# A change to a kernel

A Trainium2 kernel in raw Bass. Each change is traced through the code before it is run; then its result is given, and at the end why.

## The inputs

From the reference program:

~~~python
kernel_name = 'mk_gnn_resnorm_d2_gnn_r8_d2e7c8'
~~~

The reference program's inputs, by name, type and shape:

~~~text
x: float32 [6250, 64]
src: int32 [206250]
dst: int32 [206250]
edge_attr_64: float32 [206250, 64]
L0_gnn_W_l1: float32 [64, 128]
L0_gnn_b_l1: float32 [128]
L0_gnn_W_r1: float32 [64, 128]
L0_gnn_W_l2: float32 [128, 128]
L0_gnn_b_l2: float32 [128]
L0_gnn_W_r2: float32 [128, 128]
L0_gnn_W_out: float32 [128, 64]
L0_gnn_b_out: float32 [64]
L1_gnn_u: float32 [256, 64]
L1_gnn_W1a: float32 [128, 64]
L1_gnn_b1a: float32 [64]
L1_gnn_W1b: float32 [64, 64]
L1_gnn_b1b: float32 [64]
L1_gnn_W2a: float32 [192, 64]
L1_gnn_b2a: float32 [64]
L1_gnn_W2b: float32 [64, 64]
L1_gnn_b2b: float32 [64]
~~~

## The kernel

This version passes the check below. Parts that the changes do not touch are left out, as marked.

~~~python
from contextlib import ExitStack
import math
import concourse.bass as bass
from concourse import mybir
F32 = mybir.dt.float32
BF16 = mybir.dt.bfloat16
FP16 = mybir.dt.float16
I32 = mybir.dt.int32
I16 = mybir.dt.int16
ALU = mybir.AluOpType
ACT = mybir.ActivationFunctionType
AX_X = mybir.AxisListType.X
P = 128
N = 6250
E = 206250
F = 64
# ... lines 17 to 21 left out
SRC_BLOCKS = -(-N // P)
# ... lines 23 to 36 left out
SB_GROUPS = 56
# ... lines 38 to 46 left out
SETS = 2
# ... lines 48 to 51 left out
EG = 1024
EJ = EG // P
# ... lines 54 to 57 left out
DEEP = 6
RG = 5
NR = 8
# ... lines 61 to 64 left out
PWIN = 192
UT = 4
PRING = 4
BEFORE = 3 * (NSB - 1) + 3 - PG
UNIT_RING = 3
# ... lines 70 to 79 left out
def cell_runs(tiles):
    cuts = [0] + [b for b in range(1, NCELL) if tiles[b] != tiles[b - 1]] + [NCELL]
    runs = list(zip(cuts, cuts[1:]))
    return runs + [(NCELL, NCELL + 1)]
CELL_TILES = [cell_tiles(r) for r in range(NR)]
TILE_CELL = [b for tiles in CELL_TILES for b, n in enumerate(tiles) for _ in range(n)]
NTILES = len(TILE_CELL)
# ... lines 87 to 120 left out
assert sum(len(k) for k in SLOT_STEPS) == STEPS and sum(len(u) for u in UNIT_LOADS) == UNITS
assert FIN_ROOT + 5 < NEGC and step_slot(STEPS - 1) < LAST_STEP
assert SETS * CH == SBW and SB_GROUPS % SLOTS == SLOTS // 2
def build(nc, x, src, dst, edge_attr, Wl1, bl1, Wr1, Wl2, bl2, Wr2, Wout, bout,
          u, W1a, b1a, W1b, b1b, W2a, b2a, W2b, b2b, out):
    def dram(name, shape, dt):
        return nc.dram_tensor(name, shape, dt, kind="Internal").ap()
# ... lines 128 to 135 left out
    sorted_d = dram("sorted_edges", [NTILES * P + PRING * EG, F + 2], F32)
    with ExitStack() as ctx:
        def sb(name, shape, dt):
            return ctx.enter_context(nc.sbuf_tensor(name, shape, dt))
# ... lines 140 to 145 left out
        ar1 = sb("arena1", [P, 3 * SRC_BLOCKS * H // 2 + 2 * NCH * H + NCH * F], F32)
# ... lines 147 to 183 left out
        ident = sb("ident", [P, P], F32)
# ... lines 185 to 197 left out
        flag_i = sb("flag_i", [1, 2], I32)
# ... lines 199 to 206 left out
        Wedge = sb("Wedge", [P, 2 * F], F32)
# ... lines 208 to 218 left out
        base_i = sb("base_i", [1, NEG], I32)
# ... lines 220 to 225 left out
        src_i = over(0, EPP, I32)
        dst_i = over(4 * EPP, EPP, I32)
        lane_i = over(8 * EPP, EPP, I32)
        blk_i = over(12 * EPP, EPP, I32)
        grp_i = over(16 * EPP, EPP, I32)
        comb_rows = over(2 * SRC_BLOCKS * SBN, (RPP + HALO) * 2 * ROW, F32).rearrange("p (r c) -> p r c", c=2 * ROW)
# ... lines 232 to 234 left out
        x_rows = over(36 * EPP, SRC_BLOCKS * F, F32)
        x_rest = over(36 * EPP + 4 * SRC_BLOCKS * F, SRC_BLOCKS * F, F32)
        featT = over(0, NPAD, F32)
        sumT = over(4 * NPAD, NPAD, F32)
        ends = over(8 * NPAD, 2 * GE, I32).rearrange("p (a e) -> p a e", a=2)
        at = [0]
        at1 = [(DEEP - 2) * EJ * F]
        def edge_buf1(n, parts=P):
            w = ar1[0:parts, at1[0]:at1[0] + n]
            at1[0] += n
            return w
        def edge_buf(n, parts=P):
            w = A_raw[0:parts, 2 * at[0]:2 * (at[0] + n)].bitcast(F32)
            at[0] += n
            return w
        acc = edge_buf(N + PWIN, F + 1)
        gath = [edge_buf(EJ * F) for _ in range(DEEP)]
        attrT = [edge_buf(EJ * F) for _ in range(RING)]
        zs, ex, rl = ([edge_buf(EJ * F) for _ in range(2)] for _ in range(3))
        msg = [edge_buf(EJ * (F + 1)).rearrange("p (j f) -> p j f", j=EJ) for _ in range(RING)]
        hot = [edge_buf(EJ * WIN).rearrange("p (j n) -> p j n", j=EJ) for _ in range(RING)]
        attr = [edge_buf(EJ * F) for _ in range(2)]
        attr += [ar1[:, i * EJ * F:(i + 1) * EJ * F] for i in range(DEEP - 2)]
# ... lines 258 to 274 stand in the diff
        cnt_ps = [bank(f"cnt_ps{i}", [P, 512]) for i in range(2)]
        firsts_diag, ones_f = aggS[:, 0, 0:P], aggS[:, 1, 0:CH]
        coarse = cnt_ps[0][0:CH, 0:P]
        f16 = over(36 * EPP + 8 * SRC_BLOCKS * F, TROWS // P, I32).bitcast(I16)[:, 0:TROWS // P]
        hw = 3 * SRC_BLOCKS * H // 2
        pm_row = sb("pm_row", [P, PRING, EJ, F + 2], F32)
        hot_p.append(pm_row[:, :, :, :].rearrange("p k j f -> p (k j f)")[:, 0:UT * PWIN].rearrange("p (j n) -> p j n", j=UT))
        pm_ends = sb("pm_ends", [P, PRING, 2, EJ], I32)
        pm_cell = sb("pm_cell", [P, EJ], I32)
        pm_hot, pm_scan, pm_keep = (sb(n, [P, NCELL, EJ], FP16) for n in ("pm_hot", "pm_scan", "pm_keep"))
        pm_slot = sb("pm_slot", [P, NCELL, EJ], F32)
        pm_fits = sb("pm_fits", [P, NCELL, EJ], FP16)
# ... lines 287 to 299 stand in the diff
        h1m = [ar1[0:CH, hw + i * NCH * H:hw + (i + 1) * NCH * H].rearrange("p (c f) -> p c f", f=H) for i in range(2)]
        g2S = aggS[:, 0, :]
        h2T = aggS[:, 1, :]
        x2T = agg3S[0:F, 0, :]
# ... lines 304 to 311 left out
        src_cur = [sb(f"src_cur{i}", [P, EJ], I32) for i in range(DEEP)]
# ... lines 313 to 325 left out
        u_ps = bank("u_ps", [P, 512])
        v_ps = bank("v_ps", [P, 512])
        t_ps = bank("t_ps", [P, 512])
        t2_ps = bank("t2_ps", [P, 512])
        pads_set = sem("pads_set")
# ... lines 331 to 336 left out
        dve0 = sem("dve0")
# ... lines 338 to 387 left out
        pm_rows, PM_ROWS = x1_made, 3
        pm_blank, PM_BLANK = lane_moved, 1
        pm_const, PM_CONST = parts_found, 2
# ... lines 391 to 395 left out
        unit_in, UNIT_IN = [rows_ready, win_turned, rel_ready], [NSB, NSB + 1, (SETS + 1) * NSB + 1]
# ... lines 397 to 399 left out
        unit_turned, UNIT_TURNED = win_moved, 2 * NSB + 2
        unit_moved, UNIT_MOVED = hot_ready, NSB * SB_GROUPS
        lanes_spread, LANES_SPREAD = h_relu, NSB
        lanes_hot, LANES_HOT = win_dve, 2 * SETS * NSB
        unit_z, UNIT_Z = h_split, NSB
# ... lines 405 to 440 left out
        def _(sp):
# ... lines 442 to 466 left out
            for half in range(2):
                sp.dma_start(Wedge[half * F:(half + 1) * F, half * F:(half + 1) * F], W1a[F:2 * F, :]).then_inc(w2_in, 16)
# ... lines 469 to 482 left out
            def blank(r):
                n, top = sum(CELL_TILES[r]), sum(sum(t) for t in CELL_TILES[:r])
                sp.dma_start(sorted_d[top * P:(top + n) * P, :].rearrange("(p t) f -> p (t f)", p=P).rearrange("p (t f) -> p t f", f=2 * (F + 2)),
                             zrow[:, 0:4 * (F + 2)].bitcast(F32).unsqueeze(1).to_broadcast([P, n // 2, 2 * (F + 2)])).then_inc(pm_blank, 16)
# ... lines 487 to 595 left out
            def load_attr(h):
                g, k = PG + h, h % DEEP
                if h >= DEEP:
                    sp.wait_ge(attr_turned, h - DEEP + 1)
                if g < gE:
                    sp.dma_start(attr[k], edge_attr[g * EG:(g + 1) * EG, :].rearrange("(p j) f -> p (j f)", p=P)).then_inc(attr_in[k], 16)
                    return
# ... lines 603 to 613 stand in the diff
            sp.wait_ge(x2_kept, NSB)
            sp.wait_ge(p_stored, 16 * NSB)
            sp.dma_start(p_rows, p_d[0:SRC_BLOCKS * P, :].rearrange("(b p) f -> p b f", p=P)).then_inc(p_back, 16)
            for k in range(PRING):
# ... lines 618 to 659 left out
        def _(pool):
            pool.memset(dst_i, NO_NODE).then_inc(pads_set, 1)
            pool.memset(src_i, 0).then_inc(pads_set, 1)
            pool.memset(x_rows[:, whole * F:SRC_BLOCKS * F], 0.0).then_inc(pads_set, 1)
            pool.memset(Wedge[:, :], 0.0).then_inc(pads_set, 1)
            pool.memset(halo, 0.0).then_inc(pads_set, 1)
            pool.iota(iota_i[:, :], [[1, 512]], 0, 0).then_inc(iota_set, 1)
            pool.memset(ident[:, :], 0.0).then_inc(iota_set, 1)
# ... lines 668 to 672 left out
            pool.affine_select(out=ident[:, :], in_=ident[:, :], compare_op=ALU.not_equal, fill=1.0,
                               base=0, pattern=[[-1, P]], channel_multiplier=1).then_inc(iota_set, 1)
            pool.affine_select(out=cnt_sel[:, :], in_=cnt_sel[:, :], compare_op=ALU.not_equal, fill=1.0,
                               base=-F, pattern=[[0, 1]], channel_multiplier=1).then_inc(iota_set, 1)
# ... lines 677 to 728 left out
            pool.wait_ge(wide_out, 16)
            gather_windows(1)
            pool.wait_ge(first_in, 16 * WROWS)
            gather_fine(SOME, NSETS, fine_rest)
# ... lines 733 to 745 stand in the diff
                top = sum(sum(t) for t in CELL_TILES[:r])
                for b, e in cell_runs(tiles):
                    pool.iota(pm_first[:, r, b:e], [[(tiles + [1])[b], e - b]], top + sum(tiles[:b]), 0,
                              allow_small_or_imprecise_dtypes=True).then_inc(pm_const, 1)
# ... lines 750 to 766 left out
            for q in range(PG):
                k = q % PRING
                pool.wait_ge(pm_rows, PM_ROWS + q + 1)
                for j in range(EJ):
                    pool.indirect_dma_start(
                        out=sorted_d, out_offset=bass.IndirectOffsetOnAxis(ap=pm_to[:, k, j:j + 1], axis=0),
# ... lines 773 to 798 left out
            for k in range(DEEP):
                pool.wait_ge(idx_made, k + 1)
                gather(k, k)
                if k == 0:
                    pool.iota(iota_p, [[1, PWIN]], 1, 0, allow_small_or_imprecise_dtypes=True).then_inc(unit_set, 1)
# ... lines 804 to 829 left out
        def _(act):
# ... lines 831 to 838 left out
            act.activation(iota_code[:, :, :], iota_i[:, 0:P].unsqueeze(2).to_broadcast([P, P, 2]), ACT.Copy, bias=1.0).then_inc(consts, 1)
            act.activation(iota_w[:, :], iota_i[:, 0:WIN], ACT.Copy).then_inc(consts, 1)
            act.wait_ge(lane_made, 1)
            act.activation(comb[:, :, 0:ROW], lane_i.rearrange("p (r c) -> p r c", c=ROW), ACT.Copy).then_inc(lane_moved, 1)
            act.wait_ge(x_in, 32)
            act.activation(X12[:, :, 0:F], xr3, ACT.Copy).then_inc(x1_made, 1)
            act.wait_ge(lane_made, 2)
            act.activation(X12[:, :, F:2 * F], x_rest.rearrange("p (b f) -> p b f", f=F), ACT.Copy).then_inc(x1_made, 1)
            act.wait_ge(lane_made, 3)
            act.activation(X3[:, :, 0:F], x_rest.rearrange("p (b f) -> p b f", f=F), ACT.Copy).then_inc(x1_made, 1)
            def move_first(i):
                act.wait_ge(win_turned, i + 1)
                act.activation(laneT[:, i * CH:(i + 1) * CH], t2_ps[:, i * CH:(i + 1) * CH], ACT.Copy).then_inc(win_moved, 1)
                act.activation(codeT[:, i * CH:(i + 1) * CH], t2_ps[:, SBW + i * CH:SBW + (i + 1) * CH], ACT.Relu).then_inc(win_moved, 1)
            def move_windows(m):
                act.wait_ge(win_turned, m + 2)
                act.sem_inc(act_at, 1)
                act.activation(laneT[:, bass.ds(m * SBW, SBW)], t2_ps[:, 0:SBW], ACT.Copy).then_inc(win_moved, 1)
                act.activation(codeT[:, bass.ds(m * SBW, SBW)], t2_ps[:, SBW:2 * SBW], ACT.Relu).then_inc(win_moved, 1)
            def move_xT(m):
                act.wait_ge(xT_ready, m + 1)
                act.activation(xTs[0:F, :], t_ps[0:F, 0:SBN], ACT.Copy).then_inc(xT_moved, 1)
# ... lines 861 to 866 left out
            def move_agg(s, half):
                act.wait_ge(agg_ready, s + 1)
                act.activation(aggS[:, half, :], agg_ps[:, 0:SBN], ACT.Copy).then_inc(agg_moved, 1)
                act.activation(agg3S[:, half, :], agg3_ps[0:F + 1, 0:SBN], ACT.Copy).then_inc(agg_moved, 1)
            def move_group(s, half, b, k):
                act.wait_ge(groups_summed, (s * BODIES + b) * BG + (k + 1 + SLOTS))
                act.sem_inc(act_at, 1)
                act.activation(Asb(half)[:, :, bass.ds((b * BG + k) * GROUP, GROUP)].rearrange("p b (w j) -> p b w j", j=PAIR),
                               cnt_ps[k % 2][:, 0:SUB * CODES].rearrange("p (w b j) -> p b w j", w=SUB, j=PAIR),
                               ACT.Copy).then_inc(counts_moved, 1)
# ... lines 877 to 917 left out
            act.activation(WbT[:, 0:F], t_ps[0:F, 0:F], ACT.Copy, scale=SCALE).then_inc(wt_moved, 1)
# ... lines 919 to 927 left out
            def layer2(m, s=None, at=None):
                if not isinstance(m, int) or m < NSB - 1:
                    act.wait_ge(hT_turned, m + 1)
                    act.activation(hTs[:, :], t_ps[:, 0:SBN], ACT.Copy).then_inc(hT_moved, 1)
# ... lines 932 to 934 left out
                act.activation(h2T, t2_ps[:, 0:SBN], ACT.Copy).then_inc(h2_moved, 1)
# ... lines 936 to 940 left out
                act.activation(x2T, cnt_ps[1][0:F, 0:SBN], ACT.Copy).then_inc(x2_moved, 1)
                act.activation(x2all[:, bass.ds(at, 1), :, :].rearrange("p a c f -> p (a c) f"), x2c[:, :, :], ACT.Copy).then_inc(x2_kept, 1)
                if s == NSB - 1:
                    act.wait_ge(hT_turned, NSB)
                    act.activation(hTs[:, :], t2_ps[:, 0:SBN], ACT.Copy).then_inc(hT_moved, 1)
# ... lines 946 to 948 left out
            def move_agg2(s):
                act.wait_ge(agg2_ready, s + 1)
                act.activation(g2S, agg_ps[:, 0:SBN], ACT.Copy).then_inc(agg2_moved, 1)
# ... lines 952 to 959 left out
            with act.If_ne(act.to_reg(left), 0):
                general_begins(act)
                act.wait_ge(sums_done, 1)
                with act.Fori(0, NSB) as m:
                    act.wait_ge(h_ready, m + NSB)
                    act.sem_inc(act_at, 1)
                    act.activation(agg3S[:, 0, :], sumT[0:F + 1, bass.ds(m * SBN, SBN)], ACT.Copy).then_inc(agg_moved, 2)
                    move_xT(m + NSB)
                act.wait_ge(sums_done, 2)
                with act.Fori(0, NSB) as m:
                    act.wait_ge(u2_ready, m + NSB)
                    act.sem_inc(act_at, 1)
                    act.activation(g2S, sumT[:, bass.ds(m * SBN, SBN)], ACT.Copy).then_inc(agg2_moved, 1)
                    layer2(m + NSB, None, m)
                general_ends(act)
            def indices(h):
                act.activation(src_cur[h % DEEP][:, :], src_e[:, PG + h, :], ACT.Copy).then_inc(idx_made, 1)
            def move_attr(h):
# ... lines 978 to 980 left out
                act.activation(attrT[h % RING], t_ps[:, 0:EJ * F], ACT.Copy).then_inc(attr_moved, 1)
# ... lines 982 to 986 left out
                act.wait_ge(selu_act, 2 * h + 1)
                act.activation(ex[h % 2], rl[h % 2], ACT.Exp, bias=ln_alpha[:, 0:1], scale=-1.0).then_inc(selu_act, 1)
            def split_p(part):
                act.wait_ge(p_split, P_SPLIT + 2 * part) if part else act.wait_ge(p_back, P_BACK + 16)
# ... lines 991 to 1002 stand in the diff
                    act.wait_ge(unit_msg, UNIT_MSG + u - 1)
                act.activation(rl_p[u % 2], u_ps[:, 0:UT * F], ACT.Relu, scale=-1.0).then_inc(unit_selu, 1)
                act.wait_ge(unit_selu, UNIT_SELU + 2 * u + 1)
                act.activation(ex_p[u % 2], rl_p[u % 2], ACT.Exp, bias=ln_alpha[:, 0:1], scale=-1.0).then_inc(unit_selu, 1)
# ... lines 1007 to 1012 left out
            def fin_move(n):
# ... lines 1014 to 1016 left out
                act.activation(msgT4[n % 2][0:F, :], t2_ps[0:F, 0:SBN], ACT.Copy).then_inc(msg4_moved, 1)
# ... lines 1018 to 1027 left out
            act.activation(acc[:, :], zrow[0:F + 1, 0:1].to_broadcast([F + 1, N + PWIN]), ACT.Copy).then_inc(acc_zero, 1)
# ... lines 1029 to 1060 left out
            with act.If_ne(act.to_reg(left), 0):
                edges_end(act)
                with act.Fori(0, NEG) as g:
                    act.wait_ge(ge_added, g + 1)
                    act.sem_inc(act_at, 1)
                    act.activation(src_cur[0][:, :], src_e[:, bass.ds(g, 1), :].rearrange("p a j -> p (a j)"), ACT.Copy).then_inc(ge_idx, 1)
                    act.wait_ge(ge_turned, g + 1)
                    act.activation(attrT[0], t_ps[:, 0:EJ * F], ACT.Copy).then_inc(ge_moved, 1)
# ... lines 1069 to 1075 left out
        def _(pe):
# ... lines 1077 to 1079 left out
            def turn_first(i):
# ... lines 1081 to 1084 left out
                pe.transpose(t2_ps[:, SBW + i * CH:SBW + (i + 1) * CH], rel[:, 1, i, :], ident[0:CH, 0:CH]).then_inc(win_turned, 1)
# ... lines 1086 to 1192 left out
            pe.matmul(t2_ps[0:1, 0:1], chk[0:CH, 0:1], ones_c[0:CH, :], start=True, stop=True, skip_group_check=True).then_inc(chk_sum, 1)
            pe.transpose(t_ps[0:F, 0:F], W1bs[:, :], ident[0:F, 0:F])
            pe.matmul(v_ps[0:F, 0:1], W1bs[:, :], shift_b[:, 0:1], start=True, stop=True, skip_group_check=True).then_inc(wt_turned, 1)
# ... lines 1196 to 1201 left out
            pe.matmul(t2_ps[0:F + 1, 2 * F:3 * F], WbT[:, :], W2am[:, :], start=True, stop=True, skip_group_check=True).then_inc(wts_ready, 1)
            pe.wait_ge(wts_made, 5)
            def place_group(q):
# ... lines 1205 to 1207 left out
                pe.matmul(t_ps[:, SBN:SBN + NCELL], ones16[:, :], pm_seen[:, i % 2, :], start=False, stop=True, skip_group_check=True).then_inc(pm_off, 1)
# ... lines 1209 to 1258 left out
            def layer2(m, b, half, arrived=None):
                chunks = [slice(c * CH, (c + 1) * CH) for c in range(NCH)]
                if b == 0:
                    pe.wait_ge(gl_in, arrived) if arrived is not None else pe.wait_ge(hx_in[half], (m - half) * 16 + 32 + 16 * half)
                    if arrived is None:
                        pe.wait_ge(pm_rows, PM_ROWS + 3 * m + 3 - BEFORE)
# ... lines 1265 to 1268 left out
                    for c in range(NCH):
                        ins = pe.matmul(u_ps[0:CH, c * H:(c + 1) * H], g2S[:, chunks[c]], Wl2s[:, :], start=True, stop=True)
                    ins.then_inc(u2_ready, 1)
                if b == 1:
                    pe.wait_ge(hT_moved, m + 1)
                    for c in range(NCH):
                        ins = pe.matmul(v_ps[0:CH, c * H:(c + 1) * H], hTs[:, chunks[c]], Wr2s[:, :], start=True, stop=True)
                    ins.then_inc(v2_ready, 1)
                if b == 2:
                    pe.wait_ge(h2_ready, m + 1)
                    for c in range(NCH):
                        ins = pe.transpose(t2_ps[:, chunks[c]], hs[:, c, :], ident[0:CH, 0:CH])
# ... lines 1281 to 1286 left out
                if b == 5:
                    pe.wait_ge(x2_ready, m + 3)
                    pe.sem_inc(pe_at, 1)
                    for c in range(NCH):
                        ins = pe.transpose(cnt_ps[1][0:F, chunks[c]], x2c[:, c, :], ident[0:CH, 0:CH])
# ... lines 1292 to 1314 left out
            pe.matmul(t2_ps[:, 0:NEG], ones_r[:, :], base_f, start=True, stop=True).then_inc(bases_ready, 1)
            pe.matmul(t2_ps[:, 256:256 + NR * NCELL], ones16[:, :], pm_total[:, :, :], start=True, stop=True, skip_group_check=True).then_inc(bases_ready, 1)
            pe.wait_ge(chkB_made, 3)
            pe.matmul(t2_ps[0:1, 0:1], chk[:, 7:8], ones_c[:, :], start=True, stop=True).then_inc(chkB_sum, 1)
            def turn_attr(h):
# ... lines 1320 to 1323 left out
                for c in range(EJ // 2):
                    ins = pe.transpose(t_ps[:, c * P:(c + 1) * P], attr[k][:, c * P:(c + 1) * P], ident[:, :])
                ins.then_inc(attr_turned, 1)
            def attr_product(h):
# ... lines 1328 to 1330 left out
                for c in range(EJ // 2):
                    ins = pe.matmul(cnt_ps[h % 2][:, c * P:(c + 1) * P], attrT[h % RING][:, c * P:(c + 1) * P], Wedge[:, :], start=True, stop=True)
                ins.then_inc(z_ready, 1)
            def window_sums(h):
                pe.wait_ge(msg_made, h + 1)
                if h >= 1:
                    pe.wait_ge(acc_added, CONV_ADDS[h - 1])
                for j in range(EJ):
                    ins = pe.matmul(agg3_ps[0:F + 1, 0:WIN], msg[h % RING][:, j, :], hot[h % RING][:, j, :], start=(j == 0), stop=(j == EJ - 1))
# ... lines 1340 to 1366 stand in the diff
                            ins = pe.matmul(u_ps[:, j * F:(j + 1) * F], lane_p[u % 2][:, a, j * P:(j + 1) * P], P3[:, 2 * b + a, part, :],
                                            start=False, stop=(part == 2), skip_group_check=True)
                ins.then_inc(unit_z, 1)
            def unit_sums(u):
# ... lines 1371 to 1374 left out
                for j in range(UT):
                    ins = pe.matmul(agg_ps[0:F + 1, 0:PWIN], msg_p[u % 2][:, j, :], hot_p[u % 2][:, j, :],
                                    start=(j == 0), stop=(j == UT - 1), skip_group_check=True)
                ins.then_inc(unit_summed, 1)
            def fin_sums(n):
# ... lines 1380 to 1384 left out
                for c in range(NCH):
                    ins = pe.matmul(u_ps[0:CH, c * F:(c + 1) * F], acc[:, m * SBN + c * CH:m * SBN + (c + 1) * CH], Wc[:, :], start=True, stop=True)
                ins.then_inc(m_ready, 1)
            def fin_turn(n):
                pe.wait_ge(unit_moved, UNIT_MOVED + UNITS)
# ... lines 1390 to 1392 left out
                for c in range(NCH):
                    ins = pe.transpose(t2_ps[0:F, c * CH:(c + 1) * CH], msg4[n % 2][:, c, :], ident[0:CH, 0:CH])
                ins.then_inc(msg4_turned, 1)
            def fin_product(n):
# ... lines 1397 to 1400 left out
                for c in range(NCH):
                    ins = pe.matmul(v_ps[0:CH, c * F:(c + 1) * F], msgT4[n % 2][:, c * CH:(c + 1) * CH], W2bs[:, :], start=True, stop=True)
# ... lines 1403 to 1461 left out
        def _(dve):
            n0 = [0]
            def step(ins):
                n0[0] += 1
                ins.then_inc(dve0, 1)
                dve.wait_ge(dve0, n0[0])
# ... lines 1468 to 1472 left out
            dve.tensor_tensor(firsts_diag, ident[:, :], dst_i[:, 0:1].to_broadcast([P, P]), ALU.mult).then_inc(firsts_made, 1)
# ... lines 1474 to 1485 left out
            dve.tensor_scalar(lane_i, src_i, P - 1, None, ALU.bitwise_and).then_inc(lane_made, 1)
            dve.tensor_scalar(blk_i, src_i, 7, None, ALU.arith_shift_right).then_inc(dve0, 1)
# ... lines 1488 to 1492 left out
            def find_windows(m):
# ... lines 1494 to 1504 left out
                if first:
                    for i in range(SETS):
                        dve.tensor_scalar(rows[:, i, :], iota_w[0:CH, 0:WROWS], start[:, i:i + 1], None, ALU.add).then_inc(dve0, 1)
                    n0[0] += SETS
                    dve.wait_ge(dve0, n0[0])
# ... lines 1510 to 1564 left out
            def layer(m, at=None):
# ... lines 1566 to 1577 left out
                if general:
                    dve.wait_ge(h_stored, m * 64)
                    dve.tensor_tensor(hv[:, :, :], ht[:, :, :], grid(v_ps, H), ALU.add).then_inc(relu_made, 1)
                    dve.wait_ge(relu_made, at + 1)
                    dve.tensor_scalar(hs[:, :, :], hv[:, :, :], 0.0, None, ALU.max).then_inc(h_ready, 1)
                else:
                    if not isinstance(m, int) or m > 0:
                        dve.wait_ge(h_relu, m)
                    dve.tensor_tensor(hv[:, :, :], ht[:, :, :], grid(v_ps, H), ALU.add).then_inc(h_ready, 1)
            dve.wait_ge(consts, 2)
            step(dve.memset(zero_c[:, :], 0.0))
            step(dve.tensor_scalar(code0[:, :], code0[:, :], float(CODES), -1.0, ALU.mult, ALU.add))
# ... lines 1590 to 1620 left out
            dve.tensor_scalar(flag_i[0:1, 0:1], t2_ps[0:1, 0:1], float(E), None, ALU.not_equal).then_inc(flags, 1)
            dve.wait_ge(w2_in, 16 * 18)
            dve.tensor_scalar(u0b[:, :], shift_b[:, :], 0.0, u0[:, 0:1], ALU.mult, ALU.add).then_inc(wts_made, 1)
            dve.wait_ge(wt_turned, 1)
            dve.tensor_tensor(WbT[:, F:F + 1], v_ps[0:F, 0:1], b1bcol[:, :], ALU.add).then_inc(wts_made, 1)
            dve.wait_ge(wts_ready, 1)
            dve.tensor_tensor(c2[:, :], t2_ps[0:CH, 0:F], b2as[:, :], ALU.add).then_inc(wts_made, 1)
            dve.tensor_copy(Wc[:, :], t2_ps[0:F + 1, 2 * F:3 * F]).then_inc(wts_made, 1)
            dve.tensor_scalar(W2bs[0:F, :], W2bs[0:F, :], SCALE, None, ALU.mult)
            dve.tensor_tensor(W2bs[F:F + 1, :], t2_ps[F:F + 1, F:2 * F], b2bs[F:F + 1, :], ALU.add).then_inc(wts_made, 1)
            def normalise(link, to, var, std, m):
                link(dve.tensor_reduce(st[:, 0, :], yv[:, :, :], AX_X, ALU.add))
                link(dve.tensor_scalar(st[:, 1, :], st[:, 0, :], -1.0 / F, None, ALU.mult))
                link(dve.tensor_tensor(yd[:, :, :], yv[:, :, :], wide(st[:, 1, :], F), ALU.add))
                link(dve.tensor_tensor(yv[:, :, :], yd[:, :, :], yd[:, :, :], ALU.mult))
# ... lines 1636 to 1638 left out
            def sort_group(q):
# ... lines 1640 to 1642 left out
                step(dve.tensor_scalar(pm_cell[:, :], of, 8, None, ALU.arith_shift_right))
                dve.scalar_tensor_tensor(pm_row[:, k, :, F], pm_cell[:, :], -float(CELL), of, ALU.mult, ALU.add)
                dve.tensor_scalar(pm_row[:, k, :, F + 1], to, pm_below[:, r:r + 1], None, ALU.subtract)
                step(dve.tensor_tensor(pm_hot[:, :, :], iota_w[:, 0:NCELL].unsqueeze(2).to_broadcast([P, NCELL, EJ]),
                                       pm_cell[:, :].unsqueeze(1).to_broadcast([P, NCELL, EJ]), ALU.is_equal))
                dve.tensor_tensor_scan(pm_scan[:, :, :].rearrange("p b j -> p (b j)"), pm_keep[:, :, :].rearrange("p b j -> p (b j)"),
                                       pm_hot[:, :, :].rearrange("p b j -> p (b j)"), 0.0, ALU.mult, ALU.add).then_inc(pm_scanned, 1)
            def slot_group(q):
                r, i, k = q // RG, q % RG, q % PRING
                dve.wait_ge(pm_off, PM_OFF + q + 1)
                step(dve.tensor_tensor(pm_slot[:, :, :], pm_scan[:, :, :], t_ps[:, SBN:SBN + NCELL].unsqueeze(2).to_broadcast([P, NCELL, EJ]), ALU.add))
                step(dve.scalar_tensor_tensor(pm_fits[:, :, :], pm_slot[:, :, :], 1.0 / P, pm_first[:, r, 1:NCELL + 1].unsqueeze(2).to_broadcast([P, NCELL, EJ]),
                                              ALU.mult, ALU.is_le))
                step(dve.tensor_tensor(pm_fits[:, :, :], pm_fits[:, :, :], pm_hot[:, :, :], ALU.mult))
# ... lines 1657 to 1663 stand in the diff
                    step(dve.tensor_copy(pm_seen[:, 0, :], pm_first[:, r + 1, 0:NCELL]))
            def layer2(m, half, at=None, s=None):
                i = [0]
                at = m if at is None else at
# ... lines 1668 to 1672 left out
                if last:
                    dve.wait_ge(v2_ready, m + 1)
                    link(dve.tensor_tensor(hv[:, :, :], grid(v_ps, H), every(bl2s[:, :], H), ALU.add))
                link(dve.tensor_tensor(inv_c[:, :], inv[:, bass.ds(at, 1), :].rearrange("p a c -> p (a c)"), zero_c[:, :], ALU.add))
                dve.wait_ge(u2_ready, m + 1)
                link(dve.tensor_tensor(ht[:, :, :], grid(u_ps, H), wide(inv_c[:, :], H), ALU.mult))
                if not last:
                    dve.wait_ge(v2_ready, m + 1)
                    link(dve.tensor_tensor(hv[:, :, :], grid(v_ps, H), every(bl2s[:, :], H), ALU.add))
# ... lines 1682 to 1694 left out
                dve.tensor_tensor(x2c[:, :, :], yd[:, :, :], wide(st[:, 0, :], F), ALU.mult).then_inc(x2_ready, 1)
# ... lines 1696 to 1698 left out
                dve.wait_ge(pq_ready, m + 1)
                pq = grid(agg3_ps, 2 * F)
                dve.tensor_tensor(q2all[:, bass.ds(at, 1), :, :].rearrange("p a c f -> p (a c) f"), pq[:, :, F:2 * F], every(c2[:, :], F), ALU.add)
                if not isinstance(m, int) or m > 0:
# ... lines 1703 to 1709 stand in the diff
            for q in range(3 - BEFORE):
                slot_group(q)
                sort_group(q + 1)
            for s in range(1, NSB + 1):
# ... lines 1714 to 1754 left out
            half_way = float((PWIN - WIN) // 2)
            step(dve.tensor_tensor(base_off, bases, bases[:, :, 0:1].to_broadcast([1, NR, RG]), ALU.subtract))
            step(dve.tensor_scalar(base_off, base_off, -half_way, None, ALU.add))
            step(dve.tensor_tensor(base_off, base_off, base_off, ALU.mult))
            step(dve.tensor_scalar(base_off, base_off, half_way * half_way, None, ALU.is_le))
            step(dve.tensor_reduce(chk_p[0:1, 0:1], base_off.rearrange("a r i -> a (r i)"), AX_X, ALU.add))
            full_cells = pm_slot[:, :, :].rearrange("p b j -> p (b j)")[:, 0:NR * NCELL].rearrange("p (r b) -> p r b", b=NCELL)
            step(dve.scalar_tensor_tensor(full_cells, t2_ps[:, 256:256 + NR * NCELL].rearrange("p (r b) -> p r b", b=NCELL), 1.0 / P,
                                          pm_first[:, :, 1:NCELL + 1], ALU.mult, ALU.is_le))
            step(dve.tensor_reduce(chk_p[:, 1:2], pm_slot[:, :, :].rearrange("p b j -> p (b j)")[:, 0:NR * NCELL], AX_X, ALU.add))
            step(dve.tensor_tensor(chk_p[0:1, 2:3], chk_p[0:1, 0:1], chk_p[0:1, 1:2], ALU.add))
            dve.tensor_tensor(drel, dst_e, t2_ps[:, 0:NEG].unsqueeze(2).to_broadcast([P, NEG, EJ]), ALU.subtract).then_inc(drel_made, 1)
# ... lines 1767 to 1770 left out
            dve.tensor_scalar(in_window, flat, float(WIN), None, ALU.is_ge, ALU.add, accum_out=chk[:, 6:7]).then_inc(chkB_made, 1)
# ... lines 1772 to 1774 left out
            step(dve.tensor_tensor(chk_p[0:1, 0:1], t2_ps[0:1, 0:1], chk_p[0:1, 2:3], ALU.add))
            for n in range(FIN_EARLY):
                late = slice(fin_group(n), NEG)
                step(dve.tensor_scalar(early_groups[:, late], base_f[:, late], float((FIN_NODES[n] + 1) * SBN), None, ALU.is_ge, ALU.add,
                                       accum_out=early_bases[:, n:n + 1]))
            step(dve.tensor_copy(early_bases[:, FIN_EARLY:], chk_p[0:1, 0:1]))
            step(dve.tensor_reduce(chk_p[0:1, 1:2], early_bases[:, :], AX_X, ALU.add))
            dve.tensor_scalar(flag_i[0:1, 1:2], chk_p[0:1, 1:2], float(E + PG + NR * NCELL + sum(NEG - fin_group(n) for n in range(FIN_EARLY))), None,
                              ALU.not_equal).then_inc(flagB, 1)
            dve.wait_ge(acc_zero, RING + 1)
            step(dve.memset(agg3S[F:F + 1, :, :], 1.0))
# ... lines 1786 to 1789 left out
            def make_hot(h):
                if h >= RING:
                    dve.wait_ge(seg_ready, h - RING + 1)
                dve.tensor_tensor(hot[h % RING], agg3_ps[:, WIN:2 * WIN].unsqueeze(1).to_broadcast([P, EJ, WIN]),
                                  drel[:, PG + h, :].unsqueeze(2).to_broadcast([P, EJ, WIN]), ALU.is_equal).then_inc(hot_made, 1)
# ... lines 1795 to 1798 left out
            def add_window(g, width, sums, n):
                if n > 1:
                    dve.wait_ge(acc_added, n - 1)
                base = dve.value_load(base_i[0:1, g:g + 1], min_val=0, max_val=N - 1)
                win_acc = acc[:, bass.ds(base, width)]
# ... lines 1804 to 1808 left out
                dve.wait_ge(p_split, P_SPLIT + 2 * part + 1)
                dve.tensor_tensor(p_rows, p_rows, P3[:, :, part, :], ALU.subtract).then_inc(p_split, 1)
            def make_lanes(u):
                dve.wait_ge(lanes_spread, LANES_SPREAD + u + 1)
                if u >= 2:
# ... lines 1814 to 1820 stand in the diff
                dve.wait_ge(unit_selu, UNIT_SELU + 2 * u + 2)
                z3, e3 = (b.rearrange("p (j f) -> p j f", f=F) for b in (u_ps[:, 0:UT * F], ex_p[u % 2]))
                dve.scalar_tensor_tensor(msg_p[u % 2][:, :, 0:F], z3, 0.0, e3, ALU.max, ALU.add).then_inc(unit_msg, 1)
            def add_unit(u):
                dve.wait_ge(unit_summed, UNIT_SUMMED + u + 1)
                add_window(RG * UNIT_RANGE[u], PWIN, agg_ps[0:F + 1, 0:PWIN], UNIT_ADDS[u])
            def fin_terms(n):
                m = FIN_NODES[n]
                dve.wait_ge(m_ready, n + 1)
                dve.tensor_tensor(zm4[n % 2], grid(u_ps, F), wide(inv[:, m, :], F), ALU.mult).then_inc(zm_made, 1)
# ... lines 1831 to 1841 left out
            def fin_add(n):
# ... lines 1843 to 1846 left out
                dve.tensor_tensor(x2all[:, m, :, :], grid(v_ps, F), x2all[:, m, :, :], ALU.add).then_inc(y_kept, 1)
            def fin_centre(n):
                m, i = FIN_NODES[n], n % NSB
                dve.wait_ge(y_kept, n + 1)
                step(dve.tensor_reduce(st4[:, 0, i, :], x2all[:, m, :, :], AX_X, ALU.add))
                step(dve.tensor_scalar(st4[:, 1, i, :], st4[:, 0, i, :], -1.0 / F, None, ALU.mult))
# ... lines 1853 to 1856 left out
            def fin_inverse(first, end, roots):
                cols = slice(first % NSB, (end - 1) % NSB + 1)
                dve.wait_ge(std4, roots)
                step(dve.reciprocal(st4[:, 0, cols, :], st4[:, 2, cols, :]))
            def fin_rows(n):
                m = FIN_NODES[n]
                dve.tensor_tensor(x2all[:, m, :, :], x2all[:, m, :, :], wide(st4[:, 0, n % NSB, :], F), ALU.mult).then_inc(row_made, 1)
# ... lines 1864 to 1871 left out
            step(dve.tensor_copy(agg3_ps[:, WIN:2 * WIN], iota_w[:, :]))
            for h in range(NEGC):
# ... lines 1874 to 1876 left out
                if h == 1:
                    dve.wait_ge(unit_set, UNIT_SET + 3)
                    step(dve.tensor_copy(agg_ps[:, PWIN:2 * PWIN], iota_p))
# ... lines 1880 to 1909 left out
            with dve.If_ne(dve.to_reg(left), 0):
# ... lines 1911 to 1913 left out
                def general_edges(g, arrived):
# ... lines 1915 to 1923 left out
                    with dve.Fori(0, P) as e:
                        for j in range(EJ):
                            to = dve.value_load(dst_row[0:1, bass.ds(e * EJ + j, 1)], min_val=0, max_val=N + WIN - 1)
                            dve.tensor_tensor(acc[:, bass.ds(to, 1)], acc[:, bass.ds(to, 1)],
                                              (u_ps, v_ps)[j // 4][0:F + 1, bass.ds(e + (j % 4) * P, 1)], ALU.add).then_inc(ge_col, 1)
# ... lines 1929 to 1939 left out
def kernel(**inputs):
# ... lines 1941 to 1946 left out
    for name in _INS:
        a = _np.ascontiguousarray(inputs[name])
        arrays[f"in_{name}_dram"] = a
        args.append(nc.dram_tensor(f"in_{name}_dram", a.shape, _mybir.dt.from_np(a.dtype), kind="ExternalInput").ap())
# ... lines 1951 to 1954 left out
~~~

## The check

Each version is built for the chip and then run in the instruction-level simulator with its race detector on. The run must end, and the outputs must be finite and agree with the reference within bounds. A version can fail by a data race, a semaphore race, a deadlock, NaN or inf, wrong values, a read of memory that it has not written, or a refusal by the build. The simulator fills memory that was never written with NaN and refuses most reads of bytes that still belong to an earlier tile. The race detector takes semaphore waits and drains, with what follows from them, as order. Queue order serves between TensorE's matmuls and transposes, except in the row-tile case below; on another engine it does not order a compute instruction's write after an earlier compute instruction's read, whatever the distance. It also counts as data races, when nothing orders them, two engines on one PSUM bank and 32-partition quadrant, reads included; two matmuls from different row tiles of one tiling mode into one bank and quadrant; and two Pool instructions in which different Q7 cores both read or both write the same 16 partitions, the cores being counted from each operand's start partition. A wait on an engine's compute instruction covers its earlier compute instructions. Most reads of SBUF or PSUM bytes last written under another tensor's name are refused, padding included.

## Change 1, to the kernel above

~~~diff
--- before.py
+++ after.py
@@ -258,17 +258,18 @@
         dst_row = edge_buf(EG, 1).bitcast(I32)
         msg_p = [edge_buf(UT * (F + 1)).rearrange("p (j f) -> p j f", j=UT) for _ in range(2)]
         ex_p, rl_p = ([edge_buf(UT * F) for _ in range(2)] for _ in range(2))
-        endsT = [edge_buf(P // 2, 2 * UT).bitcast(BF16) for _ in range(2)]
+        endsT = [edge_buf(UT * P // 2, F + 1).bitcast(BF16)[F:F + 1, :] for _ in range(2)]
+        attrT_p = [edge_buf(UT * P, F)]
         assert at[0] * 4 <= 4 * SRC_BLOCKS * SBN
         P3 = edge_buf1(SRC_BLOCKS * 3 * F // 2).bitcast(BF16).rearrange("p (b a f) -> p b a f", a=3, f=F)
         p_at = at1[0]
         p_rows = edge_buf1(SRC_BLOCKS * F).rearrange("p (b f) -> p b f", f=F)
         at1[0] = p_at
-        attr_p = [edge_buf1(UT * F) for _ in range(UNIT_RING)]
-        ends_p = [edge_buf1(2 * UT) for _ in range(UNIT_RING)]
-        attrT_p = [edge_buf1(UT * F) for _ in range(UNIT_RING)]
+        rows_p = [edge_buf1(UT * (F + 2)).rearrange("p (j f) -> p j f", j=UT) for _ in range(UNIT_RING)]
         lane_p = [edge_buf1(2 * UT * P // 2).bitcast(BF16).rearrange("p (a n) -> p a n", a=2) for _ in range(2)]
         hot_p = [edge_buf1(UT * PWIN).rearrange("p (j n) -> p j n", j=UT)]
+        attrT_p.append(edge_buf1(UT * P, F))
+        at1[0] = max(at1[0], p_at + SRC_BLOCKS * F)
         iota_p = edge_buf1(PWIN)
         assert at1[0] <= 3 * SRC_BLOCKS * H // 2 + 2 * NCH * H + NCH * F
         in_window = zs[0].bitcast(mybir.dt.uint8)[:, 0:NEG * EJ]
@@ -287,13 +288,14 @@
         pm_rank, pm_else = (sb(n, [P, EJ], F32) for n in ("pm_rank", "pm_else"))
         pm_own = sb("pm_own", [P, PRING, EJ], F32)
         pm_to = sb("pm_to", [P, PRING, EJ], I32)
+        pm_place, pm_lane, pm_tile, pm_part = (sb(n, [P, EJ], I32) for n in ("pm_place", "pm_lane", "pm_tile", "pm_part"))
         pm_seen = sb("pm_seen", [P, 2, NCELL], FP16)
         pm_total = sb("pm_total", [P, NR, NCELL], FP16)
         pm_first = sb("pm_first", [P, NR, NCELL + 1], F32)
         pm_dst = sb("pm_dst", [P, NR], I32)
         pm_below = sb("pm_below", [P, NR], F32)
         before, ones16 = sb("before", [P, P], FP16), sb("ones16", [P, P], FP16)
-        pick = sb("pick", [2 * UT, UT, P], BF16)
+        pick = sb("pick", [F + 1, P], BF16)
         lane_col = sb("lane_col", [P, 2], F32)
         base_off = ht[0:1, :, :].rearrange("p c f -> p (c f)")[:, 0:PG].rearrange("p (r i) -> p r i", i=RG)
         chk_p = sb("chk_p", [P, 3], F32)
@@ -603,11 +605,11 @@
                 sp.dma_start(attr[k][0:ETAIL // EJ, :], edge_attr[te:te + ETAIL // EJ * EJ, :].rearrange("(p j) f -> p (j f)", j=EJ)).then_inc(attr_in[k], 16)
                 sp.dma_start(attr[k][ETAIL // EJ:ETAIL // EJ + 1, 0:ETAIL % EJ * F], edge_attr[te + ETAIL // EJ * EJ:E, :].rearrange("(p j) f -> p (j f)", p=1)).then_inc(attr_in[k], 16)
             def load_unit(u):
-                k, rows_u = u % UNIT_RING, sorted_d[u * UT * P:(u + 1) * UT * P, :].rearrange("(j p) f -> p j f", p=P)
+                k = u % UNIT_RING
                 if u >= UNIT_RING:
                     sp.wait_ge(lanes_hot, LANES_HOT + u - UNIT_RING + 1)
-                sp.dma_start(attr_p[k].rearrange("p (j f) -> p j f", f=F), rows_u[:, :, 0:F]).then_inc(unit_in[k], 16)
-                sp.dma_start(ends_p[k].rearrange("p (j a) -> p j a", a=2), rows_u[:, :, F:F + 2]).then_inc(unit_in[k], 16)
+                sp.dma_start(rows_p[k].rearrange("p j f -> p (j f)"),
+                             sorted_d[u * UT * P:(u + 1) * UT * P, :].rearrange("(p j) f -> p (j f)", p=P)).then_inc(unit_in[k], 16)
             te = gE * EG
             for h in range(DEEP):
                 load_attr(h)
@@ -733,13 +735,11 @@
             pool.memset(before[:, :], 1.0).then_inc(pm_const, 1)
             pool.memset(ones16[:, :], 1.0).then_inc(pm_const, 1)
             pool.memset(pm_keep[:, :, :], 1.0).then_inc(pm_const, 1)
-            pool.memset(pick[:, :, :], 0.0).then_inc(pm_const, 1)
+            pool.memset(pick[:, :], 1.0).then_inc(pm_const, 1)
             pool.wait_ge(pm_const, PM_CONST + 4)
             pool.affine_select(out=before[:, :], in_=before[:, :], compare_op=ALU.is_gt, fill=0.0,
                                base=0, pattern=[[1, P]], channel_multiplier=-1).then_inc(pm_const, 1)
             pool.memset(pm_keep[:, :, 0:1], 0.0).then_inc(pm_const, 1)
-            pool.affine_select(out=pick[:, :, :], in_=pick[:, :, :], compare_op=ALU.not_equal, fill=1.0,
-                               base=0, pattern=[[-2, UT], [0, P]], channel_multiplier=1).then_inc(pm_const, 1)
             pool.iota(lane_col[:, :], [[P, 2]], 0, 1, allow_small_or_imprecise_dtypes=True).then_inc(pm_const, 1)
             pool.iota(pm_own[:, :, :], [[EG, PRING], [1, EJ]], NTILES * P + 1, EJ, allow_small_or_imprecise_dtypes=True).then_inc(pm_const, 1)
             for r, tiles in enumerate(CELL_TILES):
@@ -991,12 +991,11 @@
                 act.activation(P3[:, :, part, :], p_rows, ACT.Copy).then_inc(p_split, 1)
             def move_unit(u):
                 act.wait_ge(unit_turned, UNIT_TURNED + u + 1)
-                if u >= UNIT_RING:
-                    act.wait_ge(unit_z, UNIT_Z + u - UNIT_RING + 1)
                 if u >= 2:
+                    act.wait_ge(unit_z, UNIT_Z + u - 1)
                     act.wait_ge(lanes_spread, LANES_SPREAD + u - 1)
-                act.activation(attrT_p[u % UNIT_RING], t2_ps[:, 0:UT * F], ACT.Copy)
-                act.activation(endsT[u % 2], t2_ps[0:2 * UT, UT * F:UT * F + P], ACT.Copy).then_inc(unit_moved, 1)
+                act.activation(attrT_p[u % 2], t2_ps[0:F, :], ACT.Copy)
+                act.activation(endsT[u % 2], t2_ps[F:F + 1, :], ACT.Copy).then_inc(unit_moved, 1)
             def unit_selu_parts(u):
                 act.wait_ge(unit_z, UNIT_Z + u + 1)
                 if u >= 2:
@@ -1340,27 +1339,23 @@
                 ins.then_inc(seg_ready, 1)
             def turn_unit(u):
                 k = u % UNIT_RING
-                pe.wait_ge(unit_in[k], UNIT_IN[k] + 32 * (u // UNIT_RING + 1))
+                pe.wait_ge(unit_in[k], UNIT_IN[k] + 16 * (u // UNIT_RING + 1))
                 if u >= 1:
                     pe.wait_ge(unit_moved, UNIT_MOVED + u)
-                for c in range(UT // 2):
-                    pe.transpose(t2_ps[:, c * P:(c + 1) * P], attr_p[k][:, c * P:(c + 1) * P], ident[:, :])
-                pe.transpose(t2_ps[0:2 * UT, UT * F:UT * F + P], ends_p[k], ident[:, :]).then_inc(unit_turned, 1)
+                for j in range(UT):
+                    ins = pe.transpose(t2_ps[0:F + 2, j * P:(j + 1) * P], rows_p[k][:, j, :], ident[:, :])
+                ins.then_inc(unit_turned, 1)
             def spread_lanes(u):
                 pe.wait_ge(unit_moved, UNIT_MOVED + u + 1)
                 if u >= 1:
                     pe.wait_ge(lanes_hot, LANES_HOT + u)
-                for j in range(UT):
-                    ins = pe.matmul(v_ps[:, j * P:(j + 1) * P], pick[:, j, :], endsT[u % 2], start=True, stop=True)
-                ins.then_inc(lanes_spread, 1)
+                pe.matmul(v_ps[:, :], pick[F:F + 1, :], endsT[u % 2], start=True, stop=True).then_inc(lanes_spread, 1)
             def unit_product(u):
                 pe.wait_ge(lanes_hot, LANES_HOT + u + 1)
                 if u >= 1:
                     pe.wait_ge(unit_msg, UNIT_MSG + u)
                 for j in range(UT):
-                    c = j // 2
-                    if j % 2 == 0:
-                        pe.matmul(u_ps[:, c * P:(c + 1) * P], attrT_p[u % UNIT_RING][:, c * P:(c + 1) * P], Wedge[:, :], start=True, stop=False, skip_group_check=True)
+                    pe.matmul(u_ps[:, j * F:(j + 1) * F], attrT_p[u % 2][:, j * P:(j + 1) * P], Wedge[0:F, 0:F], start=True, stop=False, skip_group_check=True)
                     b = TILE_CELL[u * UT + j]
                     for a in range(2 if 2 * b + 1 < SRC_BLOCKS else 1):
                         for part in range(3):
@@ -1657,7 +1652,13 @@
                 step(dve.tensor_tensor(pm_slot[:, :, :], pm_slot[:, :, :], pm_fits[:, :, :], ALU.mult))
                 step(dve.tensor_reduce(pm_rank[:, :], pm_slot[:, :, :].rearrange("p b j -> p j b"), AX_X, ALU.add))
                 step(dve.scalar_tensor_tensor(pm_else[:, :], pm_rank[:, :], 0.0, pm_own[:, k, :], ALU.is_equal, ALU.mult))
-                dve.scalar_tensor_tensor(pm_to[:, k, :], pm_rank[:, :], -1.0, pm_else[:, :], ALU.add, ALU.add).then_inc(pm_rows, 1)
+                step(dve.scalar_tensor_tensor(pm_place[:, :], pm_rank[:, :], -1.0, pm_else[:, :], ALU.add, ALU.add))
+                dve.tensor_scalar(pm_lane[:, :], pm_place[:, :], P - 1, None, ALU.bitwise_and).then_inc(dve0, 1)
+                n0[0] += 1
+                step(dve.tensor_scalar(pm_tile[:, :], pm_place[:, :], 7, None, ALU.arith_shift_right))
+                step(dve.tensor_scalar(pm_tile[:, :], pm_tile[:, :], UT - 1, None, ALU.bitwise_and))
+                step(dve.scalar_tensor_tensor(pm_part[:, :], pm_lane[:, :], float(UT - 1), pm_place[:, :], ALU.mult, ALU.add))
+                dve.scalar_tensor_tensor(pm_to[:, k, :], pm_tile[:, :], -float(P - 1), pm_part[:, :], ALU.mult, ALU.add).then_inc(pm_rows, 1)
                 to = pm_seen[:, (i + 1) % 2, :] if i < RG - 1 else pm_total[:, r, :]
                 step(dve.tensor_tensor(to, pm_seen[:, i % 2, :], pm_scan[:, :, EJ - 1], ALU.add))
                 if i == RG - 1 and r < NR - 1:
@@ -1703,7 +1704,7 @@
                     dve.wait_ge(p_stored, m * 16)
                 dve.tensor_tensor(pc[:, :, :], pq[:, :, 0:F], every(b1as[:, :], F), ALU.add).then_inc(p_ready, 1)
             dve.wait_ge(pm_dst_in, PM_DST_IN + 16)
-            dve.wait_ge(pm_const, PM_CONST + 9 + sum(len(cell_runs(t)) for t in CELL_TILES))
+            dve.wait_ge(pm_const, PM_CONST + 8 + sum(len(cell_runs(t)) for t in CELL_TILES))
             step(dve.tensor_scalar(pm_below[:, :], pm_dst[:, :], -1.0, None, ALU.add))
             step(dve.tensor_copy(pm_seen[:, 0, :], pm_first[:, 0, 0:NCELL]))
             sort_group(0)
@@ -1814,7 +1815,7 @@
                     dve.wait_ge(unit_summed, UNIT_SUMMED + u - 1)
                     dve.wait_ge(unit_z, UNIT_Z + u - 1)
                 dve.tensor_tensor(hot_p[u % 2], agg_ps[:, PWIN:2 * PWIN].unsqueeze(1).to_broadcast([P, UT, PWIN]),
-                                  ends_p[u % UNIT_RING].rearrange("p (j a) -> p j a", a=2)[:, :, 1].unsqueeze(2).to_broadcast([P, UT, PWIN]), ALU.is_equal)
+                                  rows_p[u % UNIT_RING][:, :, F + 1].unsqueeze(2).to_broadcast([P, UT, PWIN]), ALU.is_equal)
                 dve.tensor_scalar(lane_p[u % 2][:, 0, :], v_ps[:, :], lane_col[:, 0:1], None, ALU.is_equal)
                 dve.tensor_scalar(lane_p[u % 2][:, 1, :], v_ps[:, :], lane_col[:, 1:2], None, ALU.is_equal).then_inc(lanes_hot, 1)
             def make_unit_message(u):
~~~

### Trace

1. Hunks in order.
 - Buffers: `endsT` becomes one partition (64) by 512 bf16. `attrT_p[0]` is new in A_raw. `rows_p` replaces `attr_p` and `ends_p`. `attrT_p[1]` goes to `ar1`. The `at1[0] = max(...)` line is added, so `iota_p` moves.
 - Four int32 temporaries are added, and `pick` becomes `[F + 1, P]`.
 - `load_unit`: one DMA, 16 per unit, rows ordered `(p j)`.
 - Pool: `pick` is memset to 1.0 and its select is dropped.
 - `move_unit`: `unit_z` wait one unit tighter, copies from `t2_ps[0:F]` and `t2_ps[F:F+1]`.
 - PE: four transposes into `t2_ps[0:66]`, one K=1 matmul into `v_ps`, K=64 products into `u_ps`.
 - `slot_group`: destination rows are permuted. `pm_const` total goes 9 to 8. `make_lanes` reads `rows_p`.

2. Layout of `ar1`, in floats past `p_at`. `rows_p` is 3*264 = 792. `lane_p` adds 2*512, to 1816. `hot_p` adds 768, to 2584. `attrT_p[1]` adds 512, to 3096. `p_rows` ends at 49*64 = 3136, so the max puts `iota_p` at 3136..3328. Without that max the Pool iota would land in `p_rows`, which is loaded separately; with it the two are disjoint. Before, `iota_p` began at 792+768+1024+768 = 3352, so this arena shrinks.

3. `iota_p` lies 216 floats lower and may touch `h1m`, which shares `ar1` in layer 2. Could the Pool iota overtake a reader? It follows `pool.wait_ge(idx_made, k + 1)`, which ACT's `indices` raises. `indices` is defined after layer 2's code on ACT, where `act.wait_ge(hT_turned, NSB)` stands for the last block. ACT passes that wait first, so the last transposes are ordered ahead of the iota, as far as the printed lines show the readers.

4. Growth in A_raw: `endsT` goes from 2*64 to 2*256 floats and `attrT_p[0]` adds 512, so +896 floats = 3584 bytes. The total needs RING, WIN and SBN, which are left out, so it cannot be formed; the assert guards it. The base check needs first-to-fifth base offsets of about 4*31 = 124 nodes within 2*half_way = PWIN-WIN, which suggests WIN = 64, so the hot buffers are probably small.

5. Row permutation. With place = 512U + 128t + lane, `pm_part` = place + 3*lane and `pm_to` subtracts 127t: 512U + 4*lane + t. The load puts row 512U + 4p + j at partition p, slot j, so tile j, lane p: they match. For place 0 the result is 0; for place 511 (t=3, lane=127) it is 511+381-381 = 511; for place 200 (t=1, lane=72) it is 200+216-127 = 289 = 4*72+1. It is a bijection in each 512-row block. Overflow places span `PRING * EG` = 4096 rows, whole blocks, provided NTILES is a multiple of UT, which the unit structure needs. Values stay far below 2^24, so fp32 arithmetic is exact.

6. A block may straddle two regions, since `blank(r)` shows only an even tile count. Could a later blank erase a scattered row? In the Pool loop the lines from `for q in range(PG)` to the first `indirect_dma_start` are contiguous, with only the `pm_rows` wait. Any explicit blank wait must therefore stand before the whole loop, and a single wait there has to cover every region. That line is left out.

7. DVE ordering of the new temporaries. `pm_lane` increments `dve0` and `n0[0] += 1` counts it; the next `step` waits for both. The in-place `pm_tile` follows a step. `pm_to` reads `pm_tile` and `pm_part` after a step. Their overwrite in the next group comes after `step(dve.tensor_tensor(to, ...))`, a wait on a later DVE instruction that covers the earlier read. Shifts and ands are on int32, as for `lane_i`.

8. Constants. Four memsets satisfy `PM_CONST + 4`. Afterwards there are one select, one memset and two iotas: 8, the number DVE now waits for plus the runs. Every partition of `pick`, 64 included, is 1.0.

9. Load ring. `unit_in[k]` rises 16 per unit and PE waits 16*(u//3+1): u=0 gives 16, u=3 gives 32. Reuse waits for `lanes_hot` of u-3, raised by DVE after it has read `rows_p`; it follows `lanes_spread`, `unit_moved` and `unit_turned`, so the PE reads are covered as well. Each partition moves 264 contiguous floats on both sides.

10. Transposes: `rows_p[k][:, j, :]` is [128, 66], output [66, 128], four of them filling 512 fp32, one bank. Partition 64 is the lane, 65 the window index. ACT reads partitions 0..63 and then 64. `unit_moved` on the second copy covers the first, so turn u+1 does not overwrite early.

11. `spread_lanes`: `pick[F:F+1, :]` and `endsT` both start at partition 64, K=1, N=512, output one bank. The Trainium skill (TensorE) allows row starts 0/32/64/96. Lane values 0..255 are exact in bf16. Could this row tile race with another in `v_ps`? Each spread uses the same tile; `fin_product` appears to use a taller one, so there is no second row tile of this mode. DVE reads are closed by `lanes_hot`.

12. `unit_product`: `start=True` clears bits over the bank (PSUM page). Tile j's parts are all issued before tile j+1 starts, so a cleared bit harms no open sum. K=64 at row 0 and K=128 at row 0 belong to different tiling modes and overlap in rows, and both write `u_ps`; the row-tile rule names one mode. `Wedge[0:F, 0:F]` holds W1a[F:2F] from the half-0 DMA. Shapes [64,128] and [64,64] give [128,64].

13. `attrT_p` ring of two. move_unit(2) waits UNIT_Z+1, product 0 done; slot 0 is free. Can it deadlock? spread(u) needs move(u), which now needs product(u-2), previously product(u-3). `make_lanes(u)` already needs unit_z and unit_summed of u-2, so product(u-2) had to precede lanes(u), though not spread(u). The PE and ACT step orders are left out. A PE order with spread(u) ahead of product(u-2) would hang; nothing printed shows it.

14. First-use overlays: `attrT_p[1]` and `lane_p` lie over `p_rows`. ACT reaches them only through a loaded unit, and the load itself writes over `p_rows`. SP's wait for the split is left out, but `rows_p` has the same extent as the two buffers it replaces.

15. Weighing: no printed line yields a certain fault. The riskiest access is the reused `attrT_p[u % 2]`, closed by `act.wait_ge(unit_z, UNIT_Z + u - 1)`; the residual risks are a hang from that tighter wait and the A_raw assert. The version is expected to pass.

Verdict before the run: it passes the check (chance of passing: 73 in 100).

### Result

The version passed the check. It also gave the right result on a Trainium2 chip.

## Why change 1 passed

A near version failed with a data race:

~~~text
RaceCondition: Single-core race (core 0)
WRITE(arena1) without proper synchronization with prior op WRITE(arena1) which is Pool instruction #550, but this WRITE is only synchronized with Pool instructions through #218.
Prior Instruction I-2781 :  PL Iota out=[dt.float32@arena1_set+9848:[[10688, 128], [1, 192]]] pattern=[[1, 192]] base=1 channel_multiplier=0  update:S[pads_set]++1
[cut]
~~~

From that version to this one:

~~~diff
--- before.py
+++ after.py
@@ -267,7 +267,8 @@
         at1[0] = p_at
         rows_p = [edge_buf1(UT * (F + 2)).rearrange("p (j f) -> p j f", j=UT) for _ in range(UNIT_RING)]
-        attrT_p.append(edge_buf1(UT * P, F))
         lane_p = [edge_buf1(2 * UT * P // 2).bitcast(BF16).rearrange("p (a n) -> p a n", a=2) for _ in range(2)]
         hot_p = [edge_buf1(UT * PWIN).rearrange("p (j n) -> p j n", j=UT)]
+        attrT_p.append(edge_buf1(UT * P, F))
+        at1[0] = max(at1[0], p_at + SRC_BLOCKS * F)
         iota_p = edge_buf1(PWIN)
         assert at1[0] <= 3 * SRC_BLOCKS * H // 2 + 2 * NCH * H + NCH * F
~~~

The easiest place to break is `iota_p = edge_buf1(PWIN)`. After `at1[0] = p_at` the unit buffers are laid over `p_rows`, and `iota_p` follows them. Pool writes it early, right after the first gather, with no printed wait on the use of `p_rows`.

From the code, `at1` starts at 4*8*64 = 2048 and P3 adds 49*96 = 4704, so `p_at` is 6752 and `p_rows` ends at 6752+3136 = 9888. The new unit buffers take 792+512+1024+768 = 3096 and end at 9848. The line `at1[0] = max(at1[0], p_at + SRC_BLOCKS * F)` lifts the cursor to 9888, so `iota_p` fills 9888..10080, clear of `p_rows`.

The near version lacks that line. Its message puts I-2781, the Pool iota, at `arena1_set+9848`, width 192: its first 40 floats lie in the tail of `p_rows`. The later write is not named; likely it is the `p_rows` load on SP, whose printed waits are `x2_kept` and `p_stored`, or the DVE subtraction into `p_rows`. The message says it is synchronized with Pool only through #218, before #550.

Moving the `attrT_p.append` line leaves the sum at 3096. The old buffers summed to 3352, past 3136, which protected the earlier kernel. The deciding rule, that two writes to the same bytes need a wait or an explicit drain between them unless both are TensorE's matmuls or transposes outside the row-tile case, comes from the check and the message.

The trace in hindsight. The forecast was right. Step 2 decided it: "Without that max the Pool iota would land in `p_rows`" is the near version's fault, and its 3096, 3136 and 3352 recount correctly.

Step 14 is false in "ACT reaches them only through a loaded unit": ACT writes `attrT_p`, but `lane_p` is written by DVE in `make_lanes`, behind `lanes_spread`. It also omits `hot_p[0]`, at 1816..2584, which lies over `p_rows` too and is also written by DVE.

Step 6 claims too much in "Any explicit blank wait must therefore stand before the whole loop": a wait later in the loop body, in the left-out lines after the first scatter, could also hold back the next groups. Step 3 took the order on ACT from where `indices` is defined, while its calls are left out.

Steps 3, 4, 6, 13 and 14 rested on left-out lines, and step 4's WIN = 64 and step 11's `fin_product` tile were guesses. The pass settles the A_raw assert, the tighter `unit_z` wait, the blanking order and the K=1 and K=64 row tiles; the chip also gave the right result.

To carry over. When overlaid buffers in an arena shrink, recompute where the next buffer starts against the end of the longest overlay, and check whether that buffer is written early by an engine that has no wait on the overlay's use.
